# A change to a kernel

A Trainium2 kernel in raw Bass. Each change is traced through the code before it is run; then its result is given, and at the end why.

## The inputs

The reference program's inputs, by name, type and shape:

~~~text
x: float32 [32, 64, 256]
ctx_1024: float32 [32, 64, 128]
pos_1xS: int32 [1, 64]
mask_BxS2_bk0: bool [32, 64]
mask_BxS_ik0: int32 [32, 64]
L0_xattn_ln_q_g: float32 [256]
L0_xattn_ln_q_b: float32 [256]
L0_xattn_Wq: float32 [256, 1024]
L0_xattn_Wkv: float32 [128, 2048]
L0_xattn_Wo: float32 [1024, 256]
L0_xattn_attn_gate: float32 [1]
L0_xattn_ln_ff_g: float32 [256]
L0_xattn_ln_ff_b: float32 [256]
L0_xattn_W1: float32 [256, 1024]
L0_xattn_W2: float32 [1024, 256]
L0_xattn_ff_gate: float32 [1]
L1_xattn_W_mem: float32 [256, 128]
L1_xattn_W_gate: float32 [256, 512]
L1_xattn_b_gate: float32 [256]
L1_xattn_norm_w: float32 [256]
L2_xattn_ln_in_w: float32 [256]
L2_xattn_ln_post_attn_w: float32 [256]
L2_xattn_ln_post_cross_w: float32 [256]
L2_xattn_v_qkv: float32 [256, 768]
L2_xattn_l_qkv: float32 [256, 768]
L2_xattn_v_dense: float32 [256, 256]
L2_xattn_l_dense: float32 [256, 256]
L2_xattn_cq_w: float32 [256, 128]
L2_xattn_ckv_w: float32 [128, 256]
L2_xattn_cdense_w: float32 [128, 256]
L2_xattn_v_gate: float32 [256, 688]
L2_xattn_v_up: float32 [256, 688]
L2_xattn_v_down: float32 [688, 256]
L2_xattn_l_gate: float32 [256, 688]
L2_xattn_l_up: float32 [256, 688]
L2_xattn_l_down: float32 [688, 256]
L3_xattn_ln_q_g: float32 [256]
L3_xattn_ln_q_b: float32 [256]
L3_xattn_Wq: float32 [256, 1024]
L3_xattn_Wkv: float32 [128, 2048]
L3_xattn_Wo: float32 [1024, 256]
L3_xattn_attn_gate: float32 [1]
L3_xattn_ln_ff_g: float32 [256]
L3_xattn_ln_ff_b: float32 [256]
L3_xattn_W1: float32 [256, 1024]
L3_xattn_W2: float32 [1024, 256]
L3_xattn_ff_gate: float32 [1]
~~~

## The kernel

This version passes the check below. Parts that the changes do not touch are left out, as marked.

~~~python
from contextlib import ExitStack
import numpy as np
import concourse.bass as bass
from concourse import mybir
ALU = mybir.AluOpType
ACT = mybir.ActivationFunctionType
AX = mybir.AxisListType
F32 = mybir.dt.float32
F32R = mybir.dt.float32r
BF16 = mybir.dt.bfloat16
I32 = mybir.dt.int32
U8 = mybir.dt.uint8
P = 128
BATCH = 32
SEQ = 64
TOK = BATCH * SEQ
D = 256
DC = D // P
CTX = 128
TILES = TOK // P
BT = 2
BLK = BT * P
NB = TOK // BLK
BB = BLK // SEQ
HEADS = 16
PAIRS = HEADS // 2
# ... lines 27 to 31 left out
MASKED = -(2.0 ** 127)
# ... lines 33 to 42 left out
COLS = {}
def _col(name, n):
    COLS[name] = (sum(w for _, w in COLS.values()), n)
# ... lines 46 to 53 left out
NCOLS = sum(w for _, w in COLS.values())
class Ring:
    def __init__(self, core, name, banks, jobs):
        self.banks = banks
        self.full = [core.sem(f"{name}_full{b}") for b in banks]
        self.empty = [core.sem(f"{name}_empty{b}") for b in banks]
        self.at, fills, drains = {}, [0] * len(banks), [0] * len(banks)
        for n, (job, d) in enumerate(jobs):
            b = n % len(banks)
            self.at[job] = (b, fills[b], drains[b], d)
# ... lines 64 to 66 left out
    def bank(self, job):
        return self.banks[self.at[job][0]]
    def full_of(self, job):
        return self.full[self.at[job][0]]
    def empty_of(self, job):
        return self.empty[self.at[job][0]]
    def filled(self, job, t):
        b, fills, _, _ = self.at[job]
        return t * self.fills[b] + fills + 1
    def free(self, job, t):
        b, _, drains, _ = self.at[job]
        return t * self.drains[b] + drains
    def drained(self, job, t):
        b, _, drains, d = self.at[job]
        return t * self.drains[b] + drains + d
def first(t):
    return isinstance(t, int) and t == 0
# ... lines 84 to 90 left out
def wide(ap, axis, n):
    shape = list(ap.shape)
    return ap.unsqueeze(axis).broadcast_to(shape[:axis] + [n] + shape[axis:])
class Core:
    def __init__(self, nc, ctx, dram, out):
        self.nc, self.ctx, self.dram, self.out = nc, ctx, dram, out
        def sb(name, shape, dt=F32):
            return ctx.enter_context(nc.sbuf_tensor(name, shape, dt))
        self.x = sb("x", [P, TILES + BT, D])
        ctx_t = sb("ctx_t", [P, 2 * TOK + BLK], F32R)
        self.ctx_pad = ctx_t[:, 2 * TOK:2 * TOK + BLK]
        self.ctx_h, self.ctx_l = ctx_t[:, 0:TOK + BLK], ctx_t[:, TOK:2 * TOK + BLK]
# ... lines 103 to 110 stand in the diff
        self.rope = sb("rope", [P, 32])
        self.w_raw = sb("w_raw", [P, max(CHUNK)])
        self.bn = sb("bn", [P, BT, 6])
        self.mv = sb("mv", [P, BT, 2])
        self.ve = sb("ve", [P, 3, BT])
        self.rstd = sb("rstd", [P, BT])
        self.spare = sb("spare", [P, 3])
        self.phase_sems = []
        self.begun = nc.alloc_semaphore(name="begun")
# ... lines 120 to 122 left out
        self.high = nc.sbuf_top // 64 * 64
        self.psum = ctx.enter_context(nc.psum_tensor("psum", [P, 8, 512], F32))
        self.weights, self.low_end, self.high_start = [], [], []
        for n, c in enumerate(WCOLS):
            size = 2 * 4 * c
            at = self.low if n % 2 == 0 else self.high - size
# ... lines 129 to 136 left out
    def sem(self, name):
        self.phase_sems.append(self.nc.alloc_semaphore(name=name))
        return self.phase_sems[-1]
# ... lines 140 to 143 left out
    def col(self, name, rows=P):
# ... lines 145 to 152 left out
    def placer(self, n):
        at = [self.low_end[n]]
        def place(name, shape, dt=F32):
            size = int(np.prod(shape[1:])) * (2 if dt == BF16 else 4)
            size = -(-size // 64) * 64
            t = self.nc.alloc_sbuf_tensor_at(f"p{n}_{name}", shape, dt, offset=at[0])
            at[0] += size
            assert at[0] <= self.high_start[n], (n, name, at[0], self.high_start[n])
            return t
# ... lines 162 to 164 left out
def block_tiles(t):
    return bass.ds(t * BT, BT)
class NextWeights:
    def __init__(self, core, n):
        self.core, self.n = core, n
        if n < len(WEIGHTS):
            self.landed = core.sem(f"w{n}_landed")
            self.high_done = core.sem(f"w{n}_high_done")
            self.low_done = core.sem(f"w{n}_low_done")
    def load(self, sp, t):
# ... lines 175 to 179 left out
        sp.dma_start(self.core.w_raw[:, 0:c], self.core.dram[f"w{self.n}"][:, bass.ds(t * c, c)]).then_inc(self.landed, 16)
    def split(self, pool, t, ready):
        if self.n >= len(WEIGHTS):
            return
        c = CHUNK[self.n]
        h, l = self.core.weights[self.n]
        at = bass.ds(t * c, c)
        raw = self.core.w_raw[:, 0:c]
        pool.wait_ge(self.landed, 16 * t + 16)
        pool.wait_ge(ready, 1)
        pool.tensor_copy(h[:, at], raw).then_inc(self.high_done, 1)
        pool.wait_ge(self.high_done, t + 1)
        pool.tensor_tensor(l[:, at], raw, f32(h[:, at]), ALU.subtract).then_inc(self.low_done, 1)
class Norm:
    def __init__(self, core, n, kind, eps, xn, ring, last_job, ready=None):
        self.core, self.kind, self.eps, self.xn, self.ring, self.last = core, kind, eps, xn, ring, last_job
# ... lines 196 to 202 left out
    def stats(self, dve, t, src=None):
# ... lines 204 to 211 left out
    def invert(self, pool, t):
        c = self.core
        mean, var = c.mv[:, :, 0], c.mv[:, :, 1]
        eps, half = c.col(self.eps), c.col("minus_half")
# ... lines 216 to 227 left out
    def normalise(self, dve, t):
# ... lines 229 to 232 left out
        for k in range(BT):
# ... lines 234 to 239 left out
            else:
                at = bass.ds(t * BT + k, 1)
                dve.tensor_scalar(self.xn[:, k, 0, :], row, r, c.vm[:, at], ALU.mult, ALU.mult).then_inc(self.xn_done, 1)
                dve.tensor_scalar(self.xn[:, k, 1, :], row, r, c.not_vm[:, at], ALU.mult, ALU.mult).then_inc(self.xn_done, 1)
class Turned:
    def __init__(self, core, n, norm, ring, jobs, y, xh, xl, gain, shift):
        self.core, self.norm, self.ring, self.jobs = core, norm, ring, jobs
# ... lines 247 to 252 left out
        for j, job in enumerate(self.jobs):
# ... lines 254 to 263 left out
        for j, job in enumerate(self.jobs):
# ... lines 265 to 273 left out
    def split(self, dve, t):
        n = len(self.jobs)
        for j, job in enumerate(self.jobs):
            part = slice(j * DC, (j + 1) * DC)
            dve.wait_ge(self.ring.empty_of(job), self.ring.drained(job, t))
            dve.tensor_copy(self.xh[:, part, :], self.y[:, part, :]).then_inc(self.high_done, 1)
            dve.wait_ge(self.high_done, n * t + j + 1)
            dve.tensor_tensor(self.xl[:, part, :], self.y[:, part, :], f32(self.xh[:, part, :]), ALU.subtract)\
               .then_inc(self.split_done, 1)
# ... lines 283 to 287 left out
def pe_wait_free(pe, ring, job, t):
    if not (first(t) and ring.free(job, 0) == 0):
        pe.wait_ge(ring.empty_of(job), ring.free(job, t))
class Softmax:
    def __init__(self, core, n, place, ring, read_job):
        self.core, self.ring, self.read_job = core, ring, read_job
# ... lines 294 to 297 left out
        self.scored = core.sem(f"s{n}_scored")
        self.top_done = core.sem(f"s{n}_top")
        self.less_done = core.sem(f"s{n}_less")
        self.exp_done = core.sem(f"s{n}_exp")
        self.total_done = core.sem(f"s{n}_total")
        self.inverse_done = core.sem(f"s{n}_inverse")
        self.ready = core.sem(f"s{n}_ready")
    def scores(self, k):
        return self.core.psum[:, 2 * k:2 * k + 2, :].rearrange("p b (h j) -> p (b h) j", j=SEQ)
    def less_top(self, dve, t, k):
        dve.wait_ge(self.scored, BT * t + k + 1)
        dve.tensor_reduce(self.top[:, k, :], self.scores(k), AX.X, ALU.max).then_inc(self.top_done, 1)
        dve.wait_ge(self.top_done, BT * t + k + 1)
        if not first(t):
            job = self.read_job[k]
            dve.wait_ge(self.ring.full_of(job), self.ring.filled(job, t - 1))
# ... lines 314 to 318 left out
    def sums(self, dve, t, k):
        dve.wait_ge(self.exp_done, BT * t + k + 1)
        dve.tensor_reduce(self.total[:, k, :], self.e[:, k], AX.X, ALU.add).then_inc(self.total_done, 1)
# ... lines 322 to 327 left out
def turn_probabilities(pe, core, soft, ring, t, k):
    pe.wait_ge(soft.ready, BT * t + k + 1)
    for i in range(2):
        job = f"pt{k}{i}"
        pe_wait_free(pe, ring, job, t)
        for q in range(4):
            pair = 4 * i + q
# ... lines 335 to 337 left out
def keep_probabilities(act, core, ring, pt, t, k):
    for i in range(2):
        job = f"pt{k}{i}"
        act.wait_ge(ring.full_of(job), ring.filled(job, t))
        act.activation(pt[:, k, 4 * i:4 * i + 4, :], core.psum[:, ring.bank(job), :], ACT.Copy)\
           .then_inc(ring.empty_of(job), 1)
def output_high(act, core, ring, job, dst, src, done, t):
    act.wait_ge(ring.full_of(job), ring.filled(job, t))
    act.activation(dst, src, ACT.Copy).then_inc(done, 1)
def output_low(dve, core, ring, job, dst, src, high, done, count, t):
    dve.wait_ge(done, count)
    dve.tensor_tensor(dst, src, f32(high), ALU.subtract).then_inc(ring.empty_of(job), 1)
def copy_context(dve, core, ring, after, buf, sem, t):
    if not first(t):
        dve.wait_ge(ring.full_of(after), ring.filled(after, t - 1))
    for dst, src in zip(buf, (core.ctx_h, core.ctx_l)):
        dve.tensor_scalar(dst[:, :], f32(src[:, block_tokens(t)]), 1.0, None, ALU.mult).then_inc(sem, 1)
def setup(core):
# ... lines 356 to 363 stand in the diff
    posf = place("posf", [SEQ, 3, P])
    onehot = place("onehot", [SEQ, P])
    tables_sb = place("tables", [P, NCOLS - KEPT])
    def table(name, rows=P):
        a, n = COLS[name]
        return tables_sb[0:rows, a - KEPT:a - KEPT + n]
    loaded, tables, landed = core.sem("loaded"), core.sem("tables"), [core.sem(f"w0_landed{c}") for c in range(4)]
    x_landed = core.sem("x_landed")
# ... lines 372 to 378 stand in the diff
    per = TILES // GROUPS
    h, l = core.weights[0]
    raw_w = core.raw_w0
    x_tiles = dram["x"].rearrange("(t p) d -> p t d", p=P)
    with nc.Block() as block:
        @block.sync
        def _(sp):
            sp.dma_start(raw_ctx[:, :, :], dram["ctx"].rearrange("(t p) e -> p t e", p=P)).then_inc(loaded, 16)
            sp.dma_start(core.cols[:, :], dram["cols"][:, 0:KEPT]).then_inc(tables, 16)
            sp.dma_start(tables_sb[:, :], dram["cols"][:, KEPT:NCOLS]).then_inc(tables, 16)
            for c in range(n_chunks):
                sp.dma_start(raw_w[:, c * wc:(c + 1) * wc], dram["w0"][:, c * wc:(c + 1) * wc]).then_inc(landed[c], 16)
            sp.dma_start(core.x[:, 0:BT, :], x_tiles[:, 0:BT, :]).then_inc(x_landed, 16)
            sp.dma_start(core.x[:, BT:TILES, :], x_tiles[:, BT:TILES, :]).then_inc(core.x_rest, 16)
            sp.dma_start(raw_w[:, n_chunks * wc:], dram["w0"][:, n_chunks * wc:]).then_inc(core.wo_landed, 16)
# ... lines 394 to 417 stand in the diff
                done.then_inc(turned, 1)
            pe.wait_ge(rope_done, 1)
# ... lines 420 to 429 stand in the diff
                act.wait_ge(turned, g + 1)
                act.activation(core.ctx_h[:, g * per * P:(g + 1) * per * P], core.psum[:, g, :], ACT.Copy).then_inc(ctx_high, 1)
# ... lines 432 to 435 left out
        def _(dve):
            n = 0
            def chained(ins):
                nonlocal n
# ... lines 440 to 446 stand in the diff
            chained(dve.tensor_scalar(posf[:, 0, :], posf[:, 2, :], 0.0, float(SEQ - 1), ALU.max, ALU.min))
            dve.tensor_scalar(onehot[:, :], posf[:, 0, :], table("tcol", SEQ), None, ALU.is_equal).then_inc(rope_done, 1)
            chained(dve.tensor_copy(typef[:, :, :], types[:, :, :]))
            chained(dve.tensor_scalar(typef[:, :, :], typef[:, :, :], 1.0, None, ALU.is_equal))
            chained(dve.tensor_tensor(core.vm[:, 0:TILES], typef[:, 0, :], typef[:, 1, :], ALU.mult))
            dve.tensor_scalar(core.not_vm[:, 0:TILES], core.vm[:, 0:TILES], -1.0, 1.0, ALU.mult, ALU.add).then_inc(sel_done, 1)
            for g in range(GROUPS):
                part = slice(g * per * P, (g + 1) * per * P)
# ... lines 455 to 458 left out
            for c in range(1, n_chunks):
                part = slice(c * wc, (c + 1) * wc)
                dve.wait_ge(w_high, c + 1)
                dve.tensor_tensor(l[:, part], raw_w[:, part], f32(h[:, part]), ALU.subtract).then_inc(kept, 1)
def gated_attention(core, n, gate):
    nc, psum = core.nc, core.psum
    place = core.placer(n)
    xn = place("xn", [P, BT, 1, D])
    y = place("y", [P, DC, BLK])
    xh = place("xh", [P, DC, BLK], F32R)
    xl = place("xl", [P, DC, BLK], F32R)
# ... lines 470 to 483 stand in the diff
    wk, wv, wq, wo = (core.weight(n, w) for w in ("wk", "wv", "wq", "wo"))
    wq = [w.rearrange("p (c m) -> p c m", c=DC) for w in wq]
    wo_flat, wo = wo, [w.rearrange("p (c m) -> p c m", c=PAIRS) for w in wo]
    norm = Norm(core, n, "layer", "eps5", xn, ring_x, "xt")
# ... lines 488 to 508 stand in the diff
                    pool.wait_ge(core.wo_landed, 16)
                    pool.tensor_copy(wo_flat[0], raw).then_inc(wo_high, 1)
                    pool.wait_ge(wo_high, 1)
                    pool.tensor_tensor(wo_flat[1], raw, f32(wo_flat[0]), ALU.subtract).then_inc(wo_split, 1)
                late(0)
# ... lines 514 to 518 left out
        def _(pe):
            def project_keys(t, i):
                job = f"k{i}"
                pe_wait_free(pe, ring1, job, t)
                for s in range(2):
                    m = slice((2 * i + s) * P, (2 * i + s + 1) * P)
# ... lines 525 to 527 left out
            def project_queries(t, i):
# ... lines 529 to 531 left out
                pe_wait_free(pe, ring1, job, t)
                for s in range(2):
                    m = slice((2 * i + s) * P, (2 * i + s + 1) * P)
# ... lines 535 to 538 left out
            def project_values(t, k):
                pe.wait_ge(copied, 2 * t + 2)
                for i in range(2):
                    job = f"v{k}{i}"
                    pe_wait_free(pe, ring1, job, t)
                    three(pe, psum[:, ring1.bank(job), :], [b[:, k * P:(k + 1) * P] for b in (ch_b, cl_b)],
                          [w[:, i * 512:(i + 1) * 512] for w in wv], True, True).then_inc(ring1.full_of(job), 1)
# ... lines 546 to 581 stand in the diff
                pe_wait_free(pe, ring2, "wo", t)
                for k in range(BT):
                    for c in range(PAIRS):
                        done = three(pe, psum[:, ring2.bank("wo"), k * D:(k + 1) * D],
                                     [o[:, c, k * P:(k + 1) * P] for o in (oh, ol)], [w[:, c, :] for w in wo],
                                     c == 0, c == PAIRS - 1)
                done.then_inc(ring2.full_of("wo"), 1)
            def turn_rows(t):
                if not first(t):
                    pe.wait_ge(soft.less_done, BT * t - BT + 1)
                turned.transpose(pe, t)
            def head():
                project_keys(0, 0)
                project_keys(0, 1)
                turn_rows(0)
                project_queries(0, 0)
                project_queries(0, 1)
# ... lines 599 to 605 stand in the diff
                turn_rows(1)
                project_values(0, 1)
                if n == 0:
                    pe.wait_ge(wo_split, 1)
# ... lines 610 to 624 left out
            def tail():
                for k in range(BT):
                    turn_probabilities(pe, core, soft, ring2, NB - 1, k)
# ... lines 628 to 644 stand in the diff
                if full is not None:
                    act.wait_ge(ring1.full_of(job), full)
                done = act.activation(dst, src, ACT.Copy)
                if last:
                    done.then_inc(ring1.empty_of(job), 1)
            def keep_queries(t, i):
                job = f"q{i}"
                act.wait_ge(ring1.full_of(job), ring1.filled(job, t))
                act.activation(q[:, 2 * i:2 * i + 2, :], psum[:, ring1.bank(job), :], ACT.Copy, scale=0.125)\
# ... lines 654 to 672 stand in the diff
                keep_values(copy, 0, 0, 1)
                soft.exp(act, 0, 1)
            def step(u):
                keep_qk(u)
                keep_probabilities(act, core, ring2, pt, u - 1, 0)
# ... lines 678 to 680 left out
                keep_probabilities(act, core, ring2, pt, u - 1, 1)
                keep_values(copy, 0, u, 0)
# ... lines 683 to 685 left out
                keep_values(copy, 0, u, 1)
                turned.scale(act, u + 1)
            def tail():
                for k in range(BT):
                    keep_probabilities(act, core, ring2, pt, NB - 1, k)
# ... lines 691 to 694 left out
        def _(dve):
            def copy(job, full, dst, src, last=True):
                if full is not None:
                    dve.wait_ge(ring1.full_of(job), full)
                done = dve.tensor_copy(dst, src)
                if last:
                    done.then_inc(ring1.empty_of(job), 1)
# ... lines 702 to 709 stand in the diff
                dve.wait_ge(ring2.full_of("wo"), ring2.filled("wo", t))
                rows = core.x[:, block_tiles(t), :]
                dve.scalar_tensor_tensor(rows, psum[:, ring2.bank("wo"), :].rearrange("p (k d) -> p k d", k=BT), gate,
                                         rows, ALU.mult, ALU.add).then_inc(ring2.empty_of("wo"), 1)
            def head():
# ... lines 715 to 731 stand in the diff
                turned.split(dve, 1)
                keep_values(copy, 1, 0, 1)
# ... lines 734 to 744 stand in the diff
                outputs(u - 1, 0)
                soft.sums(dve, u, 0)
                soft.less_top(dve, u, 1)
                keep_values(copy, 1, u, 0)
                outputs(u - 1, 1)
                keep_values(copy, 1, u, 1)
                turned.split(dve, u + 1)
# ... lines 752 to 758 left out
def feed_forward(core, n, gate, last):
    nc, psum = core.nc, core.psum
    place = core.placer(n)
# ... lines 762 to 774 left out
    following = NextWeights(core, n + 1)
    hid_high, hid_low, started, stored = (core.sem(f"{s}{n}") for s in ("hid_high", "hid_low", "started", "stored"))
    out = core.out.rearrange("(t p) d -> p t d", p=P)
    with nc.Block() as block:
        @block.sync
        def _(sp):
            def store(t):
                if last:
                    sp.wait_ge(ring.empty_of("w2"), ring.drained("w2", t))
                    sp.dma_start(out[:, block_tiles(t), :], core.x[:, block_tiles(t), :]).then_inc(stored, 16)
# ... lines 785 to 793 left out
            def head():
                norm.invert(pool, 0)
                norm.invert(pool, 1)
                following.split(pool, 0, started)
# ... lines 798 to 802 left out
        def _(pe):
            def up(t):
                pe.wait_ge(turned.split_done, t + 1)
                for i in range(4):
                    job = f"h{i}"
                    pe_wait_free(pe, ring, job, t)
# ... lines 809 to 814 left out
            def down(t):
                pe_wait_free(pe, ring, "w2", t)
# ... lines 817 to 824 left out
            def head():
                turned.transpose(pe, 0)
                up(0)
# ... lines 828 to 844 left out
        def _(dve):
# ... lines 846 to 852 left out
            def residual(t):
                dve.wait_ge(ring.full_of("w2"), ring.filled("w2", t))
                rows = core.x[:, block_tiles(t), :]
                dve.scalar_tensor_tensor(rows, psum[:, ring.bank("w2"), :].rearrange("p (k d) -> p k d", k=BT), gate,
                                         rows, ALU.mult, ALU.add).then_inc(ring.empty_of("w2"), 1)
            def head():
                norm.stats(dve, 0)
                norm.normalise(dve, 0)
                turned.split(dve, 0)
                norm.stats(dve, 1)
                norm.normalise(dve, 1)
                split_hidden(0)
# ... lines 865 to 871 left out
def memory_gate(core, n):
    nc, psum = core.nc, core.psum
    place = core.placer(n)
    rows = place("rows", [P, BT, D])
# ... lines 876 to 883 left out
    pt = place("pt", [P, BT, P])
    ct_h, ct_l = (place(s, [P, DC, BLK], F32R) for s in ("ct_h", "ct_l"))
    tanh_z, gc, fused = (place(s, [P, BT, D]) for s in ("tanh_z", "gc", "fused"))
    ring1 = Ring(core, "m1_", (0, 1, 2, 3), [("xt", 1), ("mt", 1), ("mp", 1), ("sc", 1)])
    ring2 = Ring(core, "m2_", (4, 5, 6, 7), [("pt", 1), ("ct", 1), ("cx", 1), ("gt", 1)])
# ... lines 889 to 891 left out
    following = NextWeights(core, n + 1)
    sems = ("copied", "rows_ready", "x_high", "x_split", "top_done", "exp_done", "total_done", "inverse_done", "prob_ready",
            "ct_high", "fused_done", "zeroed")
    (copied, rows_ready, x_high, x_split, top_done, exp_done, total_done, inverse_done, prob_ready,
     ct_high, fused_done, zeroed) = (core.sem(f"m_{s}") for s in sems)
    tile = lambda k: slice(k * P, (k + 1) * P)
    banked = lambda ring, job, k=BT: psum[:, ring.bank(job), :].rearrange("p (k d) -> p k d", k=k)
    with nc.Block() as block:
# ... lines 900 to 910 left out
        def _(pe):
# ... lines 912 to 931 left out
            def score(t):
# ... lines 933 to 935 left out
                for k in range(BT):
                    for c in range(DC):
                        for b in range(2):
                            at = slice((2 * k + b) * SEQ, (2 * k + b + 1) * SEQ)
# ... lines 940 to 946 left out
                    done = pe.transpose(psum[:, ring2.bank("pt"), tile(k)], prob[:, k, :, :], core.col("ident"))
# ... lines 948 to 973 left out
            def head():
                pe.wait_ge(zeroed, 1)
                turn_rows(0)
                memory_turned(0)
                memory(0)
                score(0)
                turn_rows(1)
# ... lines 981 to 1010 left out
            def head():
                keep_y(0)
                keep(ring1, "mt", mem_t[:, :, :], banked(ring1, "mt"), 0)
                keep(ring1, "mp", mem[:, :, :], banked(ring1, "mp"), 0)
                soft(0)
                keep_y(1)
# ... lines 1017 to 1030 left out
        def _(dve):
# ... lines 1032 to 1051 left out
            def probabilities(t):
# ... lines 1053 to 1057 left out
                for b in range(2):
                    half = slice(64 * b, 64 * b + 64)
# ... lines 1060 to 1075 left out
            def head():
                bring_rows(0)
                copy_context(dve, core, ring1, "mp", (ch_b, cl_b), copied, 0)
                bring_rows(1)
                split_rows(0)
                dve.wait_ge(zeroed, 1)
                less_top(0)
                probabilities(0)
                copy_context(dve, core, ring1, "mp", (ch_b, cl_b), copied, 1)
# ... lines 1085 to 1099 left out
    for k, job in enumerate(jobs):
# ... lines 1101 to 1104 left out
    for k, job in enumerate(jobs):
# ... lines 1106 to 1111 left out
def self_attention(core, n):
    nc, psum = core.nc, core.psum
    place = core.placer(n)
    XC = 2 * DC
    HD = D // HEADS
# ... lines 1117 to 1121 left out
    keys = place("keys", [P, BB, DC, 8, SEQ])
    vals = place("vals", [P, BB, PAIRS, 2, HD])
    pt = place("pt", [P, BT, PAIRS, P])
    oh, ol = (place(s, [P, DC, BLK], F32R) for s in ("oh", "ol"))
    ring_x = Ring(core, "sx_", (0, 1), [("xv", 1), ("xo", 1)])
    ring1 = Ring(core, "s1_", (4, 5), [("qk0", 1), ("qk1", 1), ("rt0", 2), ("v0", 2), ("rt1", 2), ("v1", 2)])
    ring2 = Ring(core, "s2_", (6, 7),
                 [("pt00", 1), ("pt01", 1), ("av0", 1), ("pt10", 1), ("pt11", 1), ("av1", 1), ("d0", 1), ("d1", 1)])
# ... lines 1130 to 1133 left out
    soft = Softmax(core, n, place, ring2, ["pt01", "pt11"])
    following = NextWeights(core, n + 1)
    rotated, out_high, cleared, mixed = (core.sem(f"{s}{n}") for s in ("rotated", "out_high", "cleared", "mixed"))
    tile = lambda k: slice(k * P, (k + 1) * P)
    with nc.Block() as block:
# ... lines 1139 to 1153 left out
            def head():
                norm.invert(pool, 0)
                pool.memset(vals[:, :, :, :, :], 0.0).then_inc(cleared, 1)
                late(0)
            sweep(pool, head, late, lambda: None)
        @block.tensor
        def _(pe):
# ... lines 1161 to 1183 left out
            def score(t, k):
# ... lines 1185 to 1187 left out
                for c in range(DC):
                    bank = 2 * k + c
                    pe.matmul(psum[:, bank, :], core.ident_b[:, :], wide(core.causal[:, :], 1, 8), start=True, stop=False,
                              skip_group_check=True)
# ... lines 1192 to 1221 left out
            def head():
                turn_rows(0)
                for k in range(BT):
                    project_qk(0, k)
                turn_qk(0, 0)
                project_values(0, 0)
                turn_qk(0, 1)
                score(0, 0)
                project_values(0, 1)
                score(0, 1)
                turn_rows(1)
# ... lines 1233 to 1255 left out
        def keep_values(copy, b, t, k):
            job = f"v{k}"
            src = psum[64 * b:64 * b + 64, ring1.bank(job), 0:D].rearrange("p (a s d) -> p a s d", a=PAIRS, s=2)
# ... lines 1259 to 1262 left out
        def _(act):
            def copy(job, full, dst, src, last=True):
                if full is not None:
                    act.wait_ge(ring1.full_of(job), full)
                done = act.activation(dst, src, ACT.Copy)
                if last:
                    done.then_inc(ring1.empty_of(job), 1)
            def keep_qk(t, k):
# ... lines 1271 to 1274 left out
                src = psum[:, ring1.bank(job), D:2 * D].rearrange("p (c b j) -> p c b j", c=DC, b=2)
# ... lines 1276 to 1282 left out
            def head():
                turned.scale(act, 0)
                act.wait_ge(cleared, 1)
                for k in range(BT):
                    keep_qk(0, k)
                    keep_values(copy, 0, 0, k)
                soft.exp(act, 0, 0)
                turned.scale(act, 1)
                soft.exp(act, 0, 1)
# ... lines 1292 to 1309 left out
        def _(dve):
            def copy(job, full, dst, src, last=True):
                if full is not None:
                    dve.wait_ge(ring1.full_of(job), full)
                done = dve.tensor_copy(dst, src)
                if last:
                    done.then_inc(ring1.empty_of(job), 1)
            def rotate(t, k):
                heads, half = 2 * HEADS, HD // 2
                job = f"qk{k}"
                src = psum[:, ring1.bank(job), :].rearrange("p (h d) -> p h d", h=heads)
# ... lines 1321 to 1333 left out
            def head():
                norm.stats(dve, 0)
                norm.normalise(dve, 0)
                turned.split(dve, 0)
                for k in range(BT):
                    rotate(0, k)
                norm.stats(dve, 1)
                norm.normalise(dve, 1)
                dve.wait_ge(cleared, 1)
                keep_values(copy, 1, 0, 0)
                soft.less_top(dve, 0, 0)
                keep_values(copy, 1, 0, 1)
                soft.less_top(dve, 0, 1)
                turned.split(dve, 1)
                for k in range(BT):
                    soft.sums(dve, 0, k)
# ... lines 1350 to 1369 left out
def cross_attention(core, n):
    nc, psum = core.nc, core.psum
    place = core.placer(n)
    HD = P // HEADS
# ... lines 1374 to 1379 left out
    keys = place("keys", [P, BB, HEADS, SEQ])
    vals = place("vals", [P, BB, 4, 96])
    pt = place("pt", [P, BT, PAIRS, P])
    oh, ol = (place(s, [P, BLK], F32R) for s in ("oh", "ol"))
    ring_x = Ring(core, "cx_", (0,), [("xt", 1)])
    ring1 = Ring(core, "c1_", (4, 5), [("q", 1), ("v0", 2), ("v1", 2)])
    ring_k = Ring(core, "ck_", (2, 3), [("k0", 1), ("k1", 1)])
    ring2 = Ring(core, "c2_", (6, 7),
                 [("pt00", 1), ("pt01", 1), ("av0", 1), ("pt10", 1), ("pt11", 1), ("av1", 1), ("cd", 1)])
# ... lines 1389 to 1392 left out
    soft = Softmax(core, n, place, ring2, ["pt01", "pt11"])
    following = NextWeights(core, n + 1)
    copied, out_high, cleared = (core.sem(f"{s}{n}") for s in ("copied", "out_high", "cleared"))
    tile = lambda k: slice(k * P, (k + 1) * P)
    with nc.Block() as block:
# ... lines 1398 to 1407 left out
            def head():
                norm.invert(pool, 0)
                pool.memset(vals[:, :, :, :], 0.0).then_inc(cleared, 1)
                late(0)
# ... lines 1412 to 1469 left out
            def head():
                project_keys(0)
                turn_rows(0)
                project_queries(0)
                for k in range(BT):
                    project_values(0, k)
                    score(0, k)
                turn_rows(1)
                project_keys(1)
# ... lines 1479 to 1497 left out
        def keep_values(copy, b, t, k):
            job = f"v{k}"
            src = psum[64 * b:64 * b + 64, ring1.bank(job), 0:P].rearrange("p (a e s d) -> p a e s d", a=4, e=2, s=2)
# ... lines 1501 to 1504 left out
        def _(act):
            def copy(job, full, dst, src, last=True):
                if full is not None:
                    act.wait_ge(ring1.full_of(job), full)
                done = act.activation(dst, src, ACT.Copy)
                if last:
                    done.then_inc(ring1.empty_of(job), 1)
# ... lines 1512 to 1515 left out
            def spread_keys(t):
                act.wait_ge(ring_k.full_of("k0"), ring_k.filled("k0", t))
                src = psum[:, ring_k.bank("k0"), 0:BLK].rearrange("p (b j) -> p b j", b=BB)
# ... lines 1519 to 1523 left out
            def head():
                turned.scale(act, 0)
                spread_keys(0)
                keep_queries(0)
                act.wait_ge(cleared, 1)
                for k in range(BT):
                    keep_values(copy, 0, 0, k)
                    soft.exp(act, 0, k)
                turned.scale(act, 1)
                spread_keys(1)
# ... lines 1534 to 1551 left out
        def _(dve):
            def copy(job, full, dst, src, last=True):
                if full is not None:
                    dve.wait_ge(ring1.full_of(job), full)
                done = dve.tensor_copy(dst, src)
                if last:
                    done.then_inc(ring1.empty_of(job), 1)
            def spread_keys(t):
                dve.wait_ge(ring_k.full_of("k1"), ring_k.filled("k1", t))
                src = psum[:, ring_k.bank("k1"), 0:BLK].rearrange("p (b j) -> p b j", b=BB)
# ... lines 1562 to 1566 left out
            def residual(t):
                rows = core.x[:, block_tiles(t), :]
# ... lines 1569 to 1571 left out
            def head():
                norm.stats(dve, 0)
                norm.normalise(dve, 0)
                spread_keys(0)
                turned.split(dve, 0)
                copy_context(dve, core, ring1, "v1", (ch_b, cl_b), copied, 0)
                norm.stats(dve, 1)
                norm.normalise(dve, 1)
                dve.wait_ge(cleared, 1)
                for k in range(BT):
                    keep_values(copy, 1, 0, k)
                    soft.less_top(dve, 0, k)
                turned.split(dve, 1)
                for k in range(BT):
                    soft.sums(dve, 0, k)
                spread_keys(1)
# ... lines 1588 to 1608 left out
    nc, psum = core.nc, core.psum
    place = core.placer(n)
# ... lines 1611 to 1624 left out
    following = NextWeights(core, n + 1)
# ... lines 1626 to 1640 left out
            def head():
                norm.invert(pool, 0)
                late(0)
# ... lines 1644 to 1667 left out
            def head():
                turned.transpose(pe, 0)
                up(0)
# ... lines 1671 to 1700 left out
            def head():
                norm.stats(dve, 0)
                norm.normalise(dve, 0)
                turned.split(dve, 0)
                norm.stats(dve, 1)
                norm.normalise(dve, 1)
                hidden(0)
# ... lines 1708 to 1714 left out
def build_program(nc, dram, out, phases=tuple(range(8))):
    with ExitStack() as ctx:
        core = Core(nc, ctx, dram, out)
# ... lines 1718 to 1759 left out
    cols = np.zeros((P, NCOLS), np.float32)
    def put(name, v):
        at, n = COLS[name]
# ... lines 1763 to 1779 left out
    at, _ = COLS["cossin"]
# ... lines 1781 to 1787 left out
    after = np.concatenate([types[:, 1:], np.zeros((BATCH, 1), types.dtype)], 1)
# ... lines 1789 to 1798 left out
    dram = {k: nc.dram_tensor(f"in_{k}", v.shape, mybir.dt.from_np(v.dtype), kind="ExternalInput").ap() for k, v in packed.items()}
# ... lines 1800 to 1803 left out
~~~

## The check

Each version is built for the chip and then run in the instruction-level simulator with its race detector on. The run must end, and the outputs must be finite and agree with the reference within bounds. A version can fail by a data race, a semaphore race, a deadlock, NaN or inf, wrong values, a read of memory that it has not written, or a refusal by the build. The simulator fills memory that was never written with NaN and refuses most reads of bytes that still belong to an earlier tile.

## Change 1, to the kernel above

~~~diff
--- before.py
+++ after.py
@@ -103,8 +103,8 @@
         self.cols = sb("cols", [P, KEPT])
         self.ident_b = sb("ident_b", [P, P], BF16)
         self.causal = sb("causal", [P, SEQ], BF16)
-        self.batch_sel = sb("batch_sel", [2, P], BF16)
-        self.mask_row = sb("mask_row", [2, TILES, SEQ], BF16)
+        self.half_sel = sb("half_sel", [P, P], BF16)
+        self.mask_row = sb("mask_row", [P, TILES + BT, SEQ], BF16)
         self.gates = sb("gates", [P, 4])
         self.vm = sb("vm", [P, TILES + BT])
         self.not_vm = sb("not_vm", [P, TILES + BT])
@@ -356,8 +356,9 @@
     nc, dram = core.nc, core.dram
     place = core.placer(0)
     raw_ctx = place("raw_ctx", [P, TILES, CTX])
-    mask8 = place("mask8", [2, TILES, SEQ // 4], I32)
-    maskf = place("maskf", [2, TILES, SEQ])
+    mask8 = place("mask8", [P, TILES, SEQ // 4], I32)
+    maskf = place("maskf", [P, TILES, SEQ])
+    half_f = place("half_f", [P, P])
     types = place("types", [P, 2, TILES], I32)
     typef = place("typef", [P, 2, TILES])
     pos = place("pos", [SEQ, P], I32)
@@ -372,7 +373,7 @@
     turned, kept = core.sem("ctx_turned"), core.sem("ctx_kept")
     w_high, ctx_high, steps, rope_done = core.sem("w0_high"), core.sem("ctx_high"), core.sem("setup_steps"), core.sem("rope_done")
     tanh_done, zeroed, sel_done = core.sem("tanh_done"), core.sem("pad_zeroed"), core.sem("sel_done")
-    mask_done, pool_low = core.sem("mask_done"), core.sem("w0_pool_low")
+    mask_done, pool_low, blank = core.sem("mask_done"), core.sem("w0_pool_low"), core.sem("blank")
     n_chunks = len(landed)
     wc = (WCOLS[0] - W_ATT["wo"]) // n_chunks
     GROUPS = 4
@@ -394,24 +395,27 @@
             sp.wait_ge(x_landed, 16)
         @block.gpsimd
         def _(pool):
+            pool.memset(mask8[:, :, :], 0).then_inc(blank, 1)
+            pool.memset(half_f[:, :], 0.0).then_inc(blank, 1)
             pool.memset(core.x[:, TILES:TILES + BT, :], 0.0).then_inc(core.begun, 1)
             pool.memset(core.spare[:, :], 0.0).then_inc(zeroed, 1)
             pool.memset(f32(core.ctx_pad), 0.0).then_inc(zeroed, 1)
             pool.memset(core.vm[:, TILES:TILES + BT], 0.0).then_inc(zeroed, 1)
             pool.memset(core.not_vm[:, TILES:TILES + BT], 0.0).then_inc(zeroed, 1)
-            pool.wait_ge(tables, 16 * 5)
+            pool.wait_ge(tables, 16 * 8)
             pool.tensor_copy(core.ident_b[:, :], core.col("ident")).then_inc(zeroed, 1)
             pool.tensor_copy(core.causal[:, :], table("causal")).then_inc(zeroed, 1)
-            pool.tensor_copy(core.batch_sel[:, :], table("batch_sel", 2)).then_inc(zeroed, 1)
+            pool.tensor_copy(core.half_sel[:, :], half_f[:, :]).then_inc(zeroed, 1)
             pool.tensor_copy(maskf[:, :, :], mask8[:, :, :].bitcast(U8)).then_inc(mask_done, 1)
             pool.wait_ge(mask_done, 1)
-            pool.tensor_scalar(core.mask_row[:, :, :], maskf[:, :, :], -1.0, -MASKED, ALU.add, ALU.mult).then_inc(mask_done, 1)
+            pool.memset(core.mask_row[:, TILES:TILES + BT, :], 0.0).then_inc(mask_done, 1)
+            pool.tensor_scalar(core.mask_row[:, 0:TILES, :], maskf[:, :, :], -1.0, -MASKED, ALU.add, ALU.mult).then_inc(mask_done, 1)
             pool.wait_ge(w_high, 1)
             pool.tensor_tensor(l[:, 0:wc], raw_w[:, 0:wc], f32(h[:, 0:wc]), ALU.subtract).then_inc(pool_low, 1)
         @block.tensor
         def _(pe):
             pe.wait_ge(loaded, 16)
-            pe.wait_ge(tables, 16 * 5)
+            pe.wait_ge(tables, 16 * 8)
             for g in range(GROUPS):
                 for i in range(per):
                     done = pe.transpose(core.psum[:, g, i * P:(i + 1) * P], raw_ctx[:, g * per + i, :], core.col("ident"))
@@ -420,10 +424,14 @@
             pe.matmul(core.psum[:, 4, 0:32], onehot[:, :], table("cossin", SEQ), start=True, stop=True).then_inc(turned, 1)
         @block.scalar
         def _(act):
-            act.dma_start(mask8[:, :, :], dram["ctx_mask"]).then_inc(tables, 16)
+            act.wait_ge(blank, 2)
+            at, _ = COLS["batch_sel"]
+            for rows in (slice(0, 2), slice(SEQ, SEQ + 2)):
+                act.dma_start(mask8[rows, :, :], dram["ctx_mask"]).then_inc(tables, 16)
+                act.dma_start(half_f[rows, :], dram["cols"][0:2, at:at + P]).then_inc(tables, 16)
             act.dma_start(types[:, :, :], dram["types"]).then_inc(tables, 16)
             act.dma_start(pos[:, :], dram["pos"]).then_inc(tables, 16)
-            act.wait_ge(tables, 16 * 5)
+            act.wait_ge(tables, 16 * 8)
             a = COLS["gate0"][0]
             act.activation(core.gates[:, :], core.cols[:, a:a + 4], ACT.Tanh).then_inc(tanh_done, 1)
             for g in range(GROUPS):
@@ -440,7 +448,7 @@
                 n += 1
                 ins.then_inc(steps, 1)
                 dve.wait_ge(steps, n)
-            dve.wait_ge(tables, 16 * 5)
+            dve.wait_ge(tables, 16 * 8)
             chained(dve.tensor_copy(posf[:, 0, :], pos[:, :]))
             chained(dve.tensor_scalar(posf[:, 1, :], posf[:, 0, :], 0.0, float(SEQ), ALU.is_lt, ALU.mult))
             chained(dve.tensor_tensor(posf[:, 2, :], posf[:, 1, :], posf[:, 0, :], ALU.add))
@@ -470,14 +478,15 @@
     ch_b = place("ctx_block_h", [P, BLK], F32R)
     cl_b = place("ctx_block_l", [P, BLK], F32R)
     q = place("q", [P, PAIRS, BLK])
-    keys = place("keys", [P, PAIRS, BB, 2, SEQ])
-    vals = place("vals", [P, PAIRS, BB, 2, SEQ])
+    keys = place("keys", [P, PAIRS, BLK])
+    vals = place("vals", [P, BB, PAIRS // 2, 2, SEQ])
+    mask_now = place("mask_now", [P, BT, SEQ], BF16)
     pt = place("pt", [P, BT, PAIRS, P])
     oh = place("oh", [P, PAIRS, BLK], F32R)
     ol = place("ol", [P, PAIRS, BLK], F32R)
     ring_x = Ring(core, f"x{n}", (0,), [("xt", 1)])
     ring1 = Ring(core, f"a{n}", (4, 5),
-                 [(f"{w}{i}", d) for h in (0, 2) for w, d in (("k", 2), ("q", 1)) for i in (h, h + 1)]
+                 [(f"{w}{i}", 1) for h in (0, 2) for w in ("k", "q") for i in (h, h + 1)]
                  + [(f"v{k}{i}", 2) for k in range(BT) for i in range(2)])
     ring2 = Ring(core, f"o{n}", (6, 7),
                  [(f"{w}{k}{i}", 1) for k in range(BT) for w in ("pt", "av") for i in range(2)] + [("wo", 1)])
@@ -488,21 +497,27 @@
     turned = Turned(core, n, norm, ring_x, ["xt"], y, xh, xl, f"g{n}", f"b{n}")
     soft = Softmax(core, n, place, ring2, ["pt01", "pt11"])
     following = NextWeights(core, n + 1)
-    copied, out_high, cleared, wo_high, wo_split = (core.sem(f"{s}{n}") for s in ("copied", "out_high", "cleared", "wo_high", "wo_split"))
+    copied, out_high, started, masked, passed, wo_high, wo_split = (
+        core.sem(f"{s}{n}") for s in ("copied", "out_high", "started", "masked", "passed", "wo_high", "wo_split"))
     with nc.Block() as block:
         @block.sync
         def _(sp):
             sweep(sp, lambda: following.load(sp, 0), lambda u: following.load(sp, u), lambda: None)
         @block.gpsimd
         def _(pool):
+            pool.memset(core.spare[:, 2:3], 0.0).then_inc(started, 1)
+            def bring_mask(t):
+                if not first(t):
+                    pool.wait_ge(soft.scored, BT * t)
+                pool.tensor_copy(mask_now[:, :, :], core.mask_row[:, block_tiles(t), :]).then_inc(masked, 1)
             def late(t):
-                following.split(pool, t, cleared)
+                following.split(pool, t, started)
                 soft.divide(pool, t, 0)
                 soft.divide(pool, t, 1)
-            def head():
+                bring_mask(t + 1)
+            def head():
+                bring_mask(0)
                 norm.invert(pool, 0)
-                pool.memset(keys[:, :, :, :, :], 0.0).then_inc(cleared, 1)
-                pool.memset(vals[:, :, :, :, :], 0.0).then_inc(cleared, 1)
                 norm.invert(pool, 1)
                 if n == 0:
                     raw = core.raw_w0[:, WCOLS[0] - W_ATT["wo"]:]
@@ -546,36 +561,45 @@
             def score(t, k):
                 for job in ("k3", "q2", "q3"):
                     pe.wait_ge(ring1.empty_of(job), ring1.drained(job, t))
+                if k == 0:
+                    pe.wait_ge(masked, t + 1)
                 if not first(t):
-                    pe.wait_ge(core.begun, 1)
                     pe.wait_ge(soft.less_done, BT * t - BT + k + 1)
-                for half in range(2):
-                    bank = 2 * k + half
-                    pe.matmul(psum[:, bank, :], core.batch_sel[:, :],
-                              wide(core.mask_row[:, bass.ds(BT * t + k, 1), :].squeeze(1), 1, 8),
-                              start=True, stop=False, skip_group_check=True)
-                    for pair in range(4):
-                        pr = 4 * half + pair
+                pe.sem_inc(passed, 1)
+                for s in range(2):
+                    rows = slice(64 * s, 64 * s + 64)
+                    for b in range(2):
+                        cols = slice(64 * b, 64 * b + 64)
+                        pe.matmul(psum[cols, 2 * k + s, :], core.half_sel[rows, cols], wide(mask_now[rows, k, :], 1, 8),
+                                  start=True, stop=False, skip_group_check=True)
+                for pair in range(PAIRS):
+                    for s in range(2):
+                        rows = slice(64 * s, 64 * s + 64)
                         for b in range(2):
-                            done = pe.matmul(psum[64 * b:64 * b + 64, bank, pair * P:(pair + 1) * P],
-                                             q[:, pr, (2 * k + b) * SEQ:(2 * k + b + 1) * SEQ],
-                                             keys[:, pr, 2 * k + b, :, :], start=False, stop=True, skip_group_check=True)
+                            tokens = slice((2 * k + b) * SEQ, (2 * k + b + 1) * SEQ)
+                            done = pe.matmul(psum[64 * b:64 * b + 64, 2 * k + s, pair * SEQ:(pair + 1) * SEQ],
+                                             q[rows, pair, tokens], keys[rows, pair, tokens], start=False, stop=True,
+                                             skip_group_check=True)
                 done.then_inc(soft.scored, 1)
             def weigh(t, k):
                 for i in range(2):
                     pe.wait_ge(ring1.empty_of(f"v{k}{i}"), ring1.drained(f"v{k}{i}", t))
                 for i in range(2):
-                    job = f"av{k}{i}"
-                    for w in (f"pt{k}{i}",):
-                        pe.wait_ge(ring2.empty_of(w), ring2.drained(w, t))
-                    pe_wait_free(pe, ring2, job, t)
-                    for s in range(4):
-                        pair = 4 * i + s
-                        for b in range(2):
-                            done = pe.matmul(psum[:, ring2.bank(job), s * P + b * SEQ:s * P + (b + 1) * SEQ],
-                                             vals[:, pair, 2 * k + b, :, :], pt[:, k, pair, b * SEQ:(b + 1) * SEQ],
-                                             start=True, stop=True)
-                    done.then_inc(ring2.full_of(job), 1)
+                    pe.wait_ge(ring2.empty_of(f"pt{k}{i}"), ring2.drained(f"pt{k}{i}", t))
+                for i in range(2):
+                    pe_wait_free(pe, ring2, f"av{k}{i}", t)
+                pe.sem_inc(passed, 1)
+                for g in range(PAIRS // 2):
+                    for b in range(2):
+                        tokens = slice(b * SEQ, (b + 1) * SEQ)
+                        for i in range(2):
+                            rows, job = slice(64 * i, 64 * i + 64), f"av{k}{i}"
+                            for s in range(2):
+                                done = pe.matmul(psum[64 * s:64 * s + 64, ring2.bank(job), g * P + b * SEQ:g * P + (b + 1) * SEQ],
+                                                 vals[rows, 2 * k + b, g, s, :], pt[rows, k, 4 * s + g, tokens],
+                                                 start=True, stop=True)
+                            if g == PAIRS // 2 - 1 and b == 1:
+                                done.then_inc(ring2.full_of(job), 1)
             def project_out(t):
                 for job in ("av10", "av11"):
                     pe.wait_ge(ring2.empty_of(job), ring2.drained(job, t))
@@ -599,7 +623,6 @@
                 for p in (project_keys, project_queries):
                     for i in (2, 3):
                         p(0, i)
-                pe.wait_ge(cleared, 2)
                 score(0, 0)
                 project_values(0, 0)
                 score(0, 1)
@@ -628,17 +651,17 @@
                     weigh(NB - 1, k)
                 project_out(NB - 1)
             sweep(pe, head, step, tail)
-        def keep_keys(copy, s, t, i):
+        def keep_keys(copy, t, i):
             job = f"k{i}"
-            copy(job, ring1.filled(job, t), keys[64 * s:64 * s + 64, 2 * i:2 * i + 2, :, s, :],
-                 psum[64 * s:64 * s + 64, ring1.bank(job), :].rearrange("p (a b j) -> p a b j", a=2, b=BB))
+            copy(job, ring1.filled(job, t), keys[:, 2 * i:2 * i + 2, :],
+                 psum[:, ring1.bank(job), :].rearrange("p (a j) -> p a j", a=2))
         def keep_values(copy, b, t, k):
-            for i in range(2):
-                job = f"v{k}{i}"
-                src = psum[64 * b:64 * b + 64, ring1.bank(job), :].rearrange("p (a s d) -> p a s d", a=4, s=2)
-                for s in range(2):
-                    copy(job, ring1.filled(job, t) if s == 0 else None,
-                         vals[64 * s:64 * s + 64, 4 * i:4 * i + 4, 2 * k + b, s, :], src[:, :, s, :], s == 1)
+            for w in range(2):
+                job = f"v{k}{w}"
+                src = psum[64 * b:64 * b + 64, ring1.bank(job), :].rearrange("p (g i s d) -> p g i s d", g=2, i=2, s=2)
+                for i in range(2):
+                    copy(job, ring1.filled(job, t) if i == 0 else None,
+                         vals[64 * i:64 * i + 64, 2 * k + b, 2 * w:2 * w + 2, :, :], src[:, :, i, :, :], i == 1)
         @block.scalar
         def _(act):
             def copy(job, full, dst, src, last=True):
@@ -654,19 +677,16 @@
                    .then_inc(ring1.empty_of(job), 1)
             def keep_qk(t):
                 for h in (0, 2):
-                    for i in (h, h + 1):
-                        keep_keys(copy, 0, t, i)
+                    keep_keys(copy, t, h)
                     for i in (h, h + 1):
                         keep_queries(t, i)
             def keep_output(t, k, i):
                 job = f"av{k}{i}"
-                output_high(act, core, ring2, job, oh[:, 4 * i:4 * i + 4, k * P:(k + 1) * P],
+                output_high(act, core, ring2, job, oh[:, i::2, k * P:(k + 1) * P],
                             psum[:, ring2.bank(job), :].rearrange("p (a t) -> p a t", a=4), out_high, t)
             def head():
                 turned.scale(act, 0)
-                act.wait_ge(cleared, 1)
                 keep_qk(0)
-                act.wait_ge(cleared, 2)
                 keep_values(copy, 0, 0, 0)
                 soft.exp(act, 0, 0)
                 turned.scale(act, 1)
@@ -702,8 +722,8 @@
             def outputs(t, k):
                 for i in range(2):
                     job = f"av{k}{i}"
-                    high = oh[:, 4 * i:4 * i + 4, k * P:(k + 1) * P]
-                    output_low(dve, core, ring2, job, ol[:, 4 * i:4 * i + 4, k * P:(k + 1) * P],
+                    high = oh[:, i::2, k * P:(k + 1) * P]
+                    output_low(dve, core, ring2, job, ol[:, i::2, k * P:(k + 1) * P],
                                psum[:, ring2.bank(job), :].rearrange("p (a t) -> p a t", a=4), high, out_high,
                                4 * t + 2 * k + i + 1, t)
             def residual(t):
@@ -715,17 +735,13 @@
                 norm.stats(dve, 0)
                 norm.normalise(dve, 0)
                 turned.split(dve, 0)
-                dve.wait_ge(cleared, 1)
-                for i in (0, 1):
-                    keep_keys(copy, 1, 0, i)
+                keep_keys(copy, 0, 1)
                 copy_context(dve, core, ring1, "v11", (ch_b, cl_b), copied, 0)
                 if n == 0:
                     dve.wait_ge(core.x_rest, 16)
                 norm.stats(dve, 1)
-                for i in (2, 3):
-                    keep_keys(copy, 1, 0, i)
+                keep_keys(copy, 0, 3)
                 norm.normalise(dve, 1)
-                dve.wait_ge(cleared, 2)
                 soft.less_top(dve, 0, 0)
                 keep_values(copy, 1, 0, 0)
                 soft.less_top(dve, 0, 1)
@@ -734,11 +750,9 @@
                 for k in range(BT):
                     soft.sums(dve, 0, k)
             def step(u):
-                for i in (0, 1):
-                    keep_keys(copy, 1, u, i)
+                keep_keys(copy, u, 1)
                 copy_context(dve, core, ring1, "v11", (ch_b, cl_b), copied, u)
-                for i in (2, 3):
-                    keep_keys(copy, 1, u, i)
+                keep_keys(copy, u, 3)
                 norm.stats(dve, u + 1)
                 norm.normalise(dve, u + 1)
                 soft.less_top(dve, u, 0)
~~~

### Trace

**Step 1. Inventory of the diff, in order.**
- Core: `batch_sel` [2,P] becomes `half_sel` [P,P]. `mask_row` becomes [P,18,64].
- Setup buffers: `mask8` and `maskf` grow to P partitions, and `half_f` is new.
- Setup semaphores: `blank` is new.
- Setup Pool: two blanking memsets, a copy into `half_sel`, a pad memset of `mask_row`. `tables` counts go from 5 to 8.
- Setup ACT: waits `blank`, then four small DMAs.
- Gated attention buffers: `keys` [P,8,256], `vals` [P,4,4,2,64], new `mask_now`. Ring1 k jobs drain once.
- Pool: `started`, `bring_mask`; the `keys`/`vals` memsets go.
- PE: `score` and `weigh` use 64-row tiles on banks 2k+s and on the two av banks, plus `sem_inc(passed)`.
- ACT/DVE: `keep_keys`, `keep_values`, `oh[:, i::2]`; the `cleared` waits go.

**Step 2. Is `16 * 8` the right total?** SP issues `core.cols` and `tables_sb`, which is 2. ACT issues two pairs in the loop plus `types` and `pos`, which is 6. The total is 8, or 128. Pool, PE, ACT and DVE all wait for 128, so no partial count is used.

**Step 3. Can a DMA land before its blanking memset?** `act.wait_ge(blank, 2)` needs both Pool increments, and each is attached to its memset. Pool then reads `mask8` and `half_f` after `tables` 128, which includes those DMAs. Every partition has been written: 0-1 and 64-65 by DMA, the rest zero. `COLS["batch_sel"]` must be P wide, because the old copy filled [2,P] from it.

**Step 4. `mask_done`.** The wait for 1 can be met only by the `maskf` copy, since the memset and `tensor_scalar` follow the wait. They write slots 16-17 and 0-15, which are disjoint. Whether an omitted line waits on a higher value is not shown.

**Step 5. Values in unused rows.** Blank rows of `maskf` are 0, so `mask_row` there is (0-1)·2^127 = -2^127, which is finite in bf16. `half_sel` is 0 in those rows, so each product is a zero and not NaN. Rows 0-1 and 64-65 carry the real selector, so each 64-row tile adds the mask exactly once.

**Step 6. Shapes of the mask matmul.** `half_sel[rows, cols]` is [64,64]. `wide(mask_now[rows, k, :], 1, 8)` is [64,8,64], or 512 columns, one full bank. The output is 64 partitions from 64b. Start partitions 0 and 64 are permitted tile positions by the Trainium skill's TensorE page, and both operands start at the same partition.

**Step 7. Do two row tiles meet in one bank?** The Trainium skill's PSUM page says different row tiles may not write one bank together, while column tiles may. In `score`, s picks both the rows and bank 2k+s. In `weigh`, i picks both the rows and the bank of `av{k}{i}`. Ring2 gives indices pt00 0, pt01 1, av00 2, av01 3, pt10 4, pt11 5, av10 6, av11 7, wo 8; every av·0 sits in bank 6 and av·1 in bank 7. Full-height transposes in those banks are drained first by `ring2.drained`. Bank 0 was used by "xt"; the query projections consume its split result, and `score` waits for q3 drained.

**Step 8. Written bits.** Each mask matmul has start=True on quadrants 0-1 or 2-3 of its bank and sets all 512 columns. The head matmuls then have start=False and add. The second mask matmul clears only the other two quadrants, so nothing is lost. In `weigh` every matmul is start and stop, and nothing accumulates.

**Step 9. Head order.** Scores now hold head index h = 8s + pair. A 128-wide transpose of slot 4s+g would hold h = 8s+2g+i at rows 64i, so the pair is 2g+i. The body of the transpose is omitted, but `pt` has eight slots of 128 and the old `weigh` fixes that layout. `vals` is filled from `(g i s d)` into `2w+g` for rows 64i: pair 4w+2g+i, which agrees. The output goes to bank i, slot g, and `oh[:, i::2]` selects pairs i, i+2, i+4, i+6. Partition 64s+d matches the old `wo` layout.

**Step 10. Are all bytes of `keys` and `vals` written without the memsets?** `keys`: ACT writes i=0 and 2, DVE i=1 and 3, two pairs each over 256 tokens, giving 8 pairs. `vals`: b=0 by ACT, b=1 by DVE, for k, w, i in 0..1, covering the whole tensor. `score` waits for k3, q2 and q3; bank 4 counts cover k0, q0, k2 and q2, and bank 5 covers k1, q1, k3 and q3. `weigh` waits for both v jobs with d=2, one increment per engine.

**Step 11. Ring1 increments.** Each k job has one copy with `last=True`, so d=1 fits. Bank 5 mixes DVE (k1, k3) and ACT (q1, q3), but PE fills q1 only after k1's drain, so increments are ordered. Overwriting `keys` at t needs k0 of t filled, which PE issues after `score(t-1,1)`. Matmuls complete in order.

**Step 12. Could `masked` deadlock?** `bring_mask(0)` is first in the Pool head, giving masked=1 for `score(0,0)`. `late(0)` ends with `bring_mask(1)`, waiting scored≥2, met by `score(0,0)` and `score(0,1)`. For middle u=4, `score(4,0)` wants masked 5, from `late(3)` after `divide(3,1)`; the DVE and ACT order lets that depend only on step 3 work. The last, `bring_mask(8)`, reads tiles 16-17, the zeroed pad. Overwriting is closed by `wait_ge(soft.scored, BT * t)`. The exact order inside the PE step is omitted.

**Step 13. `passed`, `started`, `begun`.** `passed` has no waiter, so no wait can be met wrongly. `started` replaces `cleared` as the `ready` of `following.split` and is raised first on Pool. `core.begun` was raised in setup, so dropping that wait orders nothing here.

**Step 14. Space.** `keys` and `vals` fall from 16384 to 8192 bytes each; `mask_now` adds 256, `mask_row` 256 throughout, `half_f` 512 in setup. Growth elsewhere is small and the total cannot be formed. A use of `batch_sel` in omitted lines is not visible.

**Step 15. Forecast.** No fault follows from the printed lines. The riskiest new access is the paired row tiles in `score` and `weigh`, closed by tying s to bank `2 * k + s` and i to `av{k}{i}`. A pass is expected; the residual risk is a race or builder rule around the 64-row tiles.

Verdict before the run: it passes the check (chance of passing: 80 in 100).

### Result

The version passed the check. It also gave the right result on a Trainium2 chip.

## Why change 1 passed

A near version failed with a data race:

~~~text
RaceCondition: Serialization hazard (Pool instruction with Q7 core 4 reading SBUF partitions 64-79 then Pool instruction with Q7 core 0 reading SBUF partitions 64-79): the earlier instruction is Pool instruction #11 and engine Pool is only synchronized with Pool instructions through #4 when the current instruction issues; two Q7 cores both reading, or both writing, the same 16 SBUF partitions at the same time can corrupt data and hang the Pool engine (seen on trn2 hardware). Make the Pool engine wait for the earlier instruction's completion before it issues the current one.
Earlier instruction:
[cut]
~~~

From that version to this one (the hunks that bear on the fault; 5 others are left out):

~~~diff
--- before.py
+++ after.py
@@ -359,4 +359,5 @@
     mask8 = place("mask8", [P, TILES, SEQ // 4], I32)
     maskf = place("maskf", [P, TILES, SEQ])
+    half_f = place("half_f", [P, P])
     types = place("types", [P, 2, TILES], I32)
     typef = place("typef", [P, 2, TILES])
@@ -373,5 +374,5 @@
     w_high, ctx_high, steps, rope_done = core.sem("w0_high"), core.sem("ctx_high"), core.sem("setup_steps"), core.sem("rope_done")
     tanh_done, zeroed, sel_done = core.sem("tanh_done"), core.sem("pad_zeroed"), core.sem("sel_done")
-    mask_done, pool_low = core.sem("mask_done"), core.sem("w0_pool_low")
+    mask_done, pool_low, blank = core.sem("mask_done"), core.sem("w0_pool_low"), core.sem("blank")
     n_chunks = len(landed)
     wc = (WCOLS[0] - W_ATT["wo"]) // n_chunks
@@ -395,4 +396,6 @@
         @block.gpsimd
         def _(pool):
+            pool.memset(mask8[:, :, :], 0).then_inc(blank, 1)
+            pool.memset(half_f[:, :], 0.0).then_inc(blank, 1)
             pool.memset(core.x[:, TILES:TILES + BT, :], 0.0).then_inc(core.begun, 1)
             pool.memset(core.spare[:, :], 0.0).then_inc(zeroed, 1)
@@ -400,16 +403,12 @@
             pool.memset(core.vm[:, TILES:TILES + BT], 0.0).then_inc(zeroed, 1)
             pool.memset(core.not_vm[:, TILES:TILES + BT], 0.0).then_inc(zeroed, 1)
-            pool.wait_ge(tables, 16 * 6)
+            pool.wait_ge(tables, 16 * 8)
             pool.tensor_copy(core.ident_b[:, :], core.col("ident")).then_inc(zeroed, 1)
             pool.tensor_copy(core.causal[:, :], table("causal")).then_inc(zeroed, 1)
-            pool.memset(core.half_sel[:, :], 0.0).then_inc(mask_done, 1)
-            pool.memset(core.mask_row[:, :, :], 0.0).then_inc(mask_done, 1)
-            for rows in (slice(0, 2), slice(SEQ, SEQ + 2)):
-                pool.tensor_copy(maskf[rows, :, :], mask8[rows, :, :].bitcast(U8)).then_inc(mask_done, 1)
-            pool.wait_ge(mask_done, 4)
-            for rows in (slice(0, 2), slice(SEQ, SEQ + 2)):
-                pool.tensor_copy(core.half_sel[rows, :], table("batch_sel", 2)).then_inc(zeroed, 1)
-                pool.tensor_scalar(core.mask_row[rows, 0:TILES, :], maskf[rows, :, :], -1.0, -MASKED, ALU.add, ALU.mult)\
-                    .then_inc(zeroed, 1)
+            pool.tensor_copy(core.half_sel[:, :], half_f[:, :]).then_inc(zeroed, 1)
+            pool.tensor_copy(maskf[:, :, :], mask8[:, :, :].bitcast(U8)).then_inc(mask_done, 1)
+            pool.wait_ge(mask_done, 1)
+            pool.memset(core.mask_row[:, TILES:TILES + BT, :], 0.0).then_inc(mask_done, 1)
+            pool.tensor_scalar(core.mask_row[:, 0:TILES, :], maskf[:, :, :], -1.0, -MASKED, ALU.add, ALU.mult).then_inc(mask_done, 1)
             pool.wait_ge(w_high, 1)
             pool.tensor_tensor(l[:, 0:wc], raw_w[:, 0:wc], f32(h[:, 0:wc]), ALU.subtract).then_inc(pool_low, 1)
@@ -426,9 +425,12 @@
         @block.scalar
         def _(act):
-            act.dma_start(mask8[0:2, :, :], dram["ctx_mask"]).then_inc(tables, 16)
-            act.dma_start(mask8[SEQ:SEQ + 2, :, :], dram["ctx_mask"]).then_inc(tables, 16)
+            act.wait_ge(blank, 2)
+            at, _ = COLS["batch_sel"]
+            for rows in (slice(0, 2), slice(SEQ, SEQ + 2)):
+                act.dma_start(mask8[rows, :, :], dram["ctx_mask"]).then_inc(tables, 16)
+                act.dma_start(half_f[rows, :], dram["cols"][0:2, at:at + P]).then_inc(tables, 16)
             act.dma_start(types[:, :, :], dram["types"]).then_inc(tables, 16)
             act.dma_start(pos[:, :], dram["pos"]).then_inc(tables, 16)
-            act.wait_ge(tables, 16 * 6)
+            act.wait_ge(tables, 16 * 8)
             a = COLS["gate0"][0]
             act.activation(core.gates[:, :], core.cols[:, a:a + 4], ACT.Tanh).then_inc(tanh_done, 1)
~~~

All Pool compute instructions printed in setup and `gated_attention` name operands from partition 0, so each Q7 core keeps the same 16 partitions throughout. The easiest place to break this was filling rows 64 and 65 of the selector and mask.

The near version did that on Pool. For `rows` = `slice(SEQ, SEQ + 2)` it ran `pool.tensor_copy(maskf[rows, :, :], mask8[rows, :, :].bitcast(U8))`, so core 0 reads partitions 64-79. The copies of `core.col("ident")` and `table("causal")` before it span 128 partitions, and there core 4 reads 64-79. No wait stands between them. The message reports that hazard; the causal copy followed by the copy starting at 64 is the likely pair, since the message as cut names neither.

Here the rows are placed by `act.dma_start(mask8[rows, :, :], dram["ctx_mask"])` and `act.dma_start(half_f[rows, :], ...)`. Pool then reads full height: it copies `half_f[:, :]` and `mask8[:, :, :]`, and its `tensor_scalar` reads `maskf[:, :, :]`. `act.wait_ge(blank, 2)` keeps the DMAs behind the two blanking memsets, and `pool.wait_ge(tables, 16 * 8)` keeps the copies behind the DMAs.

The deciding rule, no overlap of two Q7 cores on the same 16 partitions, comes from the message; counting cores from the operand's start is a settled fact. The Trainium skill's GPSIMD page supports the missing barrier between Pool instructions.

The trace in hindsight. The forecast was right. Steps 2 and 3 came nearest to deciding it: they traced the new DMAs, the blanking and the full count of 128. They never asked which Q7 core touches partitions 64-79, so the risk that broke the near version was left unexamined, though the printed Pool lines close it.

Step 11's "which PE issues after `score(t-1,1)`" and step 12's middle trip rest on the left-out PE step; step 9 rests on the left-out transpose body. The pass and the correct chip result settle those doubts for this version, along with the 64-row tiles, the space and any unseen `mask_done` wait or `batch_sel` use.

To carry over. When a change gives Pool operands that start at a partition other than 0, map each Q7 core from that start and look for a completion wait or an explicit drain against every earlier or later Pool instruction, neighbouring or not, in which a different Q7 core touches the same 16 partitions, both reading or both writing. Where DMAs place the odd rows instead, check their order after the blanking and before the full-height reads.
